# A change to a kernel

A Trainium2 kernel in raw Bass. Each change is traced through the code before it is run; then its result is given, and at the end why.

## The inputs

From the reference program:

~~~python
kernel_name = 'mk_dlrm_tower_d1_rec_r8_7a28a4'
~~~

The reference program's inputs, by name, type and shape:

~~~text
dense_ctx: float32 [512, 16]
ids: int32 [512, 26]
tbl_0: float32 [1250, 32]
tbl_1: float32 [125000, 32]
tbl_2: float32 [125000, 32]
tbl_3: float32 [1250, 32]
tbl_4: float32 [1000, 32]
tbl_5: float32 [1000, 32]
tbl_6: float32 [12500, 32]
tbl_7: float32 [12500, 32]
tbl_8: float32 [1250, 32]
tbl_9: float32 [1250, 32]
tbl_10: float32 [1250, 32]
tbl_11: float32 [1250, 32]
tbl_12: float32 [125000, 32]
tbl_13: float32 [1000, 32]
tbl_14: float32 [125000, 32]
tbl_15: float32 [1000, 32]
tbl_16: float32 [12500, 32]
tbl_17: float32 [12500, 32]
tbl_18: float32 [1250, 32]
tbl_19: float32 [1250, 32]
tbl_20: float32 [125000, 32]
tbl_21: float32 [125000, 32]
tbl_22: float32 [1250, 32]
tbl_23: float32 [125000, 32]
tbl_24: float32 [1000, 32]
tbl_25: float32 [1000, 32]
W_top1: float32 [272, 512]
b_top1: float32 [512]
W_top2: float32 [512, 256]
b_top2: float32 [256]
W_top3: float32 [256, 1]
L0_rec_W1: float32 [128, 26, 26]
L0_rec_b1: float32 [128]
L0_rec_W2: float32 [128, 128, 26]
L0_rec_b2: float32 [128]
~~~

## The kernel

This version passes the check below.

~~~python
from contextlib import ExitStack
import concourse.bass as bass
from concourse import mybir
F32 = mybir.dt.float32
U32 = mybir.dt.uint32
ALU = mybir.AluOpType
ACT = mybir.ActivationFunctionType
def dlrm_cin_tower(nc, dense_ctx, ids, tables, w_top1, b_top1, w_top2, b_top2, w_top3, w1, b1, w2, b2, out):
    P = 128
    BATCH, FIELDS = ids.shape
    K = tables[0].shape[1]
    H1, H2 = w1.shape[0], w2.shape[0]
    DENSE = dense_ctx.shape[1]
    TOP1, TOP2 = w_top2.shape
    TILES = BATCH // P
    QUADS = P // K
    BL = P // QUADS
    C = FIELDS // 2
    ND = C // 2 + 1
    WRAP = ND - 1
    LIN = C + WRAP
    PAIRS = ND * C
    ROWS = LIN + PAIRS
    COLS = FIELDS + 1
    GROUP = 4
    GROUPS = BL // GROUP
    EXT = 2 * C - 1
    CW = 2 * ROWS + 1
    MID1 = TOP1 // P
    MID2 = TOP2 // P
    CROSS = C * C
    PER_BANK = 512 // P
    assert (P, K, H1, H2) == (128, 32, 128, 128) and FIELDS == 2 * C and C % 2 == 1 and ROWS <= P
    with ExitStack() as ctx:
        def sb(name, shape, dt=F32):
            return ctx.enter_context(nc.sbuf_tensor(name, shape, dt))
        def bank(name):
            return ctx.enter_context(nc.psum_tensor(name, [P, 512], F32))
        def sem(name):
            return ctx.enter_context(nc.semaphore(name))
        ids_sb = sb("ids_sb", [P, TILES, FIELDS], U32)
        rows_sb = sb("rows_sb", [P, TILES, FIELDS * K])
        feat = sb("feat", [P, 2, 2, ROWS, BL])
        diag = sb("diag", [P, 2, BL, QUADS, COLS])
        mom = sb("mom", [ROWS, COLS, 2, P])
        coef = sb("coef", [P, FIELDS, CW])
        coefT = sb("coefT", [ROWS, FIELDS, 2, P])
        startup = feat[:, 1].rearrange("p c r b -> p (c r b)")
        w2_nat = startup[:, 0:H1 * FIELDS].rearrange("h (m l) -> h m l", l=FIELDS)
        w2T = startup[:, H1 * FIELDS:2 * H1 * FIELDS].rearrange("m (l h) -> m l h", l=FIELDS)
        w1_sb = sb("w1_sb", [P, FIELDS, FIELDS])
        w1s = sb("w1s", [P, CW])
        cross = sb("cross", [P, 2, EXT, C])
        bsum = sb("bsum", [P, 2, ROWS])
        bsumT = sb("bsumT", [ROWS, 2, P])
        w1T = sb("w1T", [ROWS, 2, P])
        crossT = sb("crossT", [C, C, P])
        ident = sb("ident", [P, P])
        bias_in = sb("bias_in", [P, 2])
        bias_z = sb("bias_z", [P, 2])
        dense_sb = sb("dense_sb", [P, TILES, DENSE])
        denseT = sb("denseT", [32, BATCH])
        wt1 = sb("wt1", [P, 2, TOP1])
        wt1d = sb("wt1d", [DENSE + 1, TOP1])
        wt2 = sb("wt2", [P, MID1, TOP2])
        wt3 = sb("wt3", [P, MID2])
        bt2 = sb("bt2", [P, MID2])
        z_sb = sb("z_sb", [P, 2, P])
        h1_sb = sb("h1_sb", [P, MID1 * P])
        h2_sb = sb("h2_sb", [P, MID2, P])
        y_sb = sb("y_sb", [1, BATCH])
        ring = [bank(f"ring{i}") for i in range(4)]
        z_ps = bank("z_ps")
        h1_ps = bank("h1_ps")
        h2_ps = bank("h2_ps")
        y_ps = bank("y_ps")
        s_ids = sem("s_ids")
        s_w1 = sem("s_w1")
        s_w2 = sem("s_w2")
        s_dense = sem("s_dense")
        s_top = sem("s_top")
        s_rows = [sem(f"s_rows{t}") for t in range(TILES)]
        s_zero = sem("s_zero")
        s_w1s = sem("s_w1s")
        s_w2T_pe = sem("s_w2T_pe")
        s_w2T = sem("s_w2T")
        s_own_pe = sem("s_own_pe")
        s_own = sem("s_own")
        s_other_pe = sem("s_other_pe")
        s_other = sem("s_other")
        s_bsum = sem("s_bsum")
        s_ct_pe = sem("s_ct_pe")
        s_ct_act = sem("s_ct_act")
        s_ct_dve = sem("s_ct_dve")
        s_dense_pe = sem("s_dense_pe")
        s_denseT = sem("s_denseT")
        s_fieldsT = sem("s_fieldsT")
        s_wrap = sem("s_wrap")
        s_pairs = sem("s_pairs")
        s_diag = sem("s_diag")
        s_mom_pe = sem("s_mom_pe")
        s_mom = sem("s_mom")
        s_z_pe = sem("s_z_pe")
        s_z = sem("s_z")
        s_h1_pe = sem("s_h1_pe")
        s_h1 = sem("s_h1")
        s_h2_pe = sem("s_h2_pe")
        s_h2 = sem("s_h2")
        s_y_pe = sem("s_y_pe")
        s_y = sem("s_y")
        s_out = sem("s_out")
        BANKS_W2T = -(-FIELDS // PER_BANK)
        OWN_PER_BANK = 2
        OTHER_PER_BANK = 3
        own_banks = [range(f, min(f + OWN_PER_BANK, FIELDS)) for f in range(0, FIELDS, OWN_PER_BANK)]
        other_banks = [range(f, min(f + OTHER_PER_BANK, FIELDS)) for f in range(0, FIELDS, OTHER_PER_BANK)]
        turns = [(coef[:, l, c * ROWS:(c + 1) * ROWS], ROWS, coefT[:, l, c, :])
                 for l in range(FIELDS) for c in range(2)]
        turn_banks = [(turns[n:n + PER_BANK], coefT[:, n // 2:n // 2 + PER_BANK // 2].rearrange(
            "r l c h -> r (l c h)")) for n in range(0, 2 * FIELDS, PER_BANK)]
        turn_banks.append(([(w1s[:, c * ROWS:(c + 1) * ROWS], ROWS, None) for c in range(2)],
                           w1T[:, :, :].rearrange("r c h -> r (c h)")))
        turn_banks.append(([(bsum[:, c, :], ROWS, None) for c in range(2)],
                           bsumT[:, :, :].rearrange("r c h -> r (c h)")))
        for l0 in range(0, C, PER_BANK):
            l1 = min(l0 + PER_BANK, C)
            turn_banks.append(([(cross[:, 0, WRAP:WRAP + C, l], C, None) for l in range(l0, l1)],
                               crossT[:, l0:l1, :].rearrange("i l h -> i (l h)")))
        def turned(eng, upto):
            eng.wait_ge(s_ct_act, (upto + 1) // 2)
            if upto // 2 > 0:
                eng.wait_ge(s_ct_dve, upto // 2)
        block = ctx.enter_context(nc.Block())
        @block.sync
        def _(sp):
            sp.dma_start(ids_sb[:, :, :], ids.bitcast(U32).rearrange("(t p) f -> p t f", p=P)).then_inc(s_ids, 16)
            sp.dma_start(w2_nat, w2).then_inc(s_w2, 16)
            sp.dma_start(w1_sb[:, :, :], w1).then_inc(s_w1, 16)
            with nc.allow_non_contiguous_dma(reason="a few hundred biases"):
                sp.dma_start(bias_in[:, 0:1], b1.rearrange("(p a) -> p a", a=1)).then_inc(s_w1, 16)
                sp.dma_start(bias_in[:, 1:2], b2.rearrange("(p a) -> p a", a=1)).then_inc(s_w1, 16)
                sp.dma_start(dense_sb[:, :, :], dense_ctx.rearrange("(t p) f -> p t f", p=P)).then_inc(s_dense, 16)
                sp.dma_start(wt1[:, :, :], w_top1[0:2 * P, :].rearrange("(c p) n -> p c n", p=P)).then_inc(s_top, 16)
                sp.dma_start(wt1d[0:DENSE, :], w_top1[2 * P:2 * P + DENSE, :]).then_inc(s_top, 16)
                sp.dma_start(wt1d[DENSE:DENSE + 1, :], b_top1.rearrange("(a n) -> a n", a=1)).then_inc(s_top, 16)
                sp.dma_start(wt2[:, :, :], w_top2.rearrange("(c p) n -> p c n", p=P)).then_inc(s_top, 16)
                sp.dma_start(wt3[:, :], w_top3.rearrange("(c p) a -> p (c a)", p=P)).then_inc(s_top, 16)
                sp.dma_start(bt2[:, :], b_top2.rearrange("(c p) -> p c", p=P)).then_inc(s_top, 16)
            sp.wait_ge(s_y, 1)
            sp.dma_start(out.rearrange("b a -> a b"), y_sb[:, :]).then_inc(s_out, 16)
            sp.wait_ge(s_out, 16)
        @block.gpsimd
        def _(pool):
            nc.gpsimd.memset(ident[:, :], 0.0).then_inc(s_zero, 1)
            pool.wait_ge(s_zero, 1)
            nc.gpsimd.affine_select(out=ident[:, :], in_=ident[:, :], compare_op=ALU.not_equal, fill=1.0, base=0,
                                    pattern=[[-1, P]], channel_multiplier=1).then_inc(s_zero, 1)
            pool.wait_ge(s_ids, 16)
            for t in range(TILES):
                for f in range(FIELDS):
                    nc.gpsimd.indirect_dma_start(
                        rows_sb[:, t, f * K:(f + 1) * K], None, tables[f],
                        bass.IndirectOffsetOnAxis(ap=ids_sb[:, t, f:f + 1], axis=0)).then_inc(s_rows[t], 16)
        @block.scalar
        def _(act):
            def copy_diag(t):
                act.wait_ge(s_fieldsT, t + 1)
                if t == 0:
                    act.wait_ge(s_w1s, 2)
                if t >= 2:
                    act.wait_ge(s_mom_pe, 2 * GROUPS * (t - 1))
                for q in range(QUADS):
                    src = feat[q * K:(q + 1) * K, t % 2, :, 0:C, :]
                    dst = diag[q * K:(q + 1) * K, t % 2, :, q, 0:FIELDS].rearrange("p b (c i) -> p c i b", c=2)
                    nc.scalar.copy(dst, src).then_inc(s_diag, 1)
            def copy_moments(t):
                for n in range(2 * GROUPS):
                    c, g = divmod(n, GROUPS)
                    act.wait_ge(s_mom_pe, 2 * GROUPS * t + n + 1)
                    if n == 0 and t >= 1:
                        act.wait_ge(s_z_pe, t)
                    src = ring[n % 4][0:ROWS, 0:GROUP * QUADS * COLS].rearrange(
                        "r (b q l) -> r b q l", b=GROUP, q=QUADS)
                    dst = mom[:, :, c, :].rearrange("r l (q g b) -> r g b q l", q=QUADS, b=GROUP)[:, g]
                    nc.scalar.copy(dst, src).then_inc(s_mom, 1)
            def copy_z(t):
                act.wait_ge(s_z_pe, t + 1)
                if t >= 1:
                    act.wait_ge(s_h1_pe, t)
                for n in range(2):
                    nc.scalar.activation(z_sb[:, n, :], z_ps[:, n * P:(n + 1) * P], ACT.Identity,
                                         bias=bias_z[:, n:n + 1]).then_inc(s_z, 1)
            for n in range(BANKS_W2T):
                f0, f1 = n * PER_BANK, min((n + 1) * PER_BANK, FIELDS)
                act.wait_ge(s_w2T_pe, n + 1)
                nc.scalar.copy(w2T[:, f0:f1, :].rearrange("m l h -> m (l h)"),
                               ring[n % 4][:, 0:(f1 - f0) * P]).then_inc(s_w2T, 1)
            for n, fs in enumerate(own_banks):
                act.wait_ge(s_own_pe, n + 1)
                nc.scalar.copy(coef[:, fs[0]:fs[-1] + 1, :].rearrange("h l r -> h (l r)"),
                               ring[n % 4][:, 0:len(fs) * CW]).then_inc(s_own, 1)
            copy_diag(0)
            copy_moments(0)
            for n, (group, dst) in enumerate(turn_banks):
                if n % 2 == 0:
                    act.wait_ge(s_ct_pe, n + 1)
                    nc.scalar.copy(dst, ring[n % 4][0:group[0][1], 0:len(group) * P]).then_inc(s_ct_act, 1)
            for t in range(1, TILES):
                copy_diag(t)
                if t == 1:
                    act.wait_ge(s_w1s, 3)
                copy_z(t - 1)
                copy_moments(t)
            copy_z(TILES - 1)
        @block.vector
        def _(dve):
            nc.vector.memset(w1s[:, :], 0.0).then_inc(s_w1s, 1)
            nc.vector.memset(diag[:, :, :, :, :].rearrange("p u b q l -> p (u b q l)"), 0.0)
            nc.vector.memset(bsum[:, :, :], 0.0)
            nc.vector.memset(denseT[:, :], 1.0).then_inc(s_w1s, 1)
            dve.wait_ge(s_w1s, 2)
            for u in range(2):
                for q in range(QUADS):
                    last = nc.vector.memset(diag[q * K:(q + 1) * K, u, :, q, FIELDS], 1.0)
            dve.wait_ge(s_w1, 48)
            nc.vector.tensor_scalar(bias_z[:, :], bias_in[:, :], float(K), None, ALU.mult).then_inc(s_w1s, 1)
            pairs = w1s[:, 0:2 * ROWS].rearrange("m (c r) -> m c r", c=2)[:, :, LIN:ROWS].rearrange(
                "m c (d i) -> m d c i", d=ND)
            for c in range(2):
                for d in range(ND):
                    for i0, i1 in ((0, C - d), (C - d, C)):
                        if i0 == i1:
                            continue
                        j0 = (i0 + d) % C
                        n = i1 - i0
                        whole = w1_sb[:, :, :].rearrange("m i j -> m (i j)")
                        a = (c * C + i0) * FIELDS + c * C + j0
                        b = (c * C + j0) * FIELDS + c * C + i0
                        ij = whole[:, a:a + (n - 1) * (FIELDS + 1) + 1:FIELDS + 1]
                        ji = whole[:, b:b + (n - 1) * (FIELDS + 1) + 1:FIELDS + 1]
                        dst = pairs[:, d, c, i0:i1]
                        if d == 0:
                            nc.vector.tensor_copy(dst, ij)
                        else:
                            nc.vector.tensor_tensor(dst, ij, ji, ALU.add)
                x = slice(c * C, (c + 1) * C)
                y = slice((1 - c) * C, (2 - c) * C)
                nc.vector.tensor_tensor(cross[:, c, WRAP:WRAP + C, :], w1_sb[:, x, y],
                                        w1_sb[:, y, x].rearrange("m j i -> m i j"), ALU.add).then_inc(s_w1s, 1)
            nc.vector.tensor_copy(w1s[:, 2 * ROWS:CW], bias_in[:, 0:1]).then_inc(s_w1s, 1)
            dve.wait_ge(s_w1s, 5)
            for c in range(2):
                nc.vector.tensor_copy(cross[:, c, 0:WRAP, :], cross[:, c, C:C + WRAP, :])
                nc.vector.tensor_copy(cross[:, c, WRAP + C:EXT, :], cross[:, c, WRAP:2 * WRAP, :]).then_inc(s_w1s, 1)
            dve.wait_ge(s_dense_pe, 1)
            nc.vector.tensor_copy(denseT[0:DENSE, :], y_ps[0:DENSE, 0:BATCH]).then_inc(s_denseT, 1)
            def transpose_fields(t):
                dve.wait_ge(s_rows[t], 16 * FIELDS)
                if t == 1:
                    dve.wait_ge(s_other_pe, len(other_banks))
                if t >= 2:
                    dve.wait_ge(s_mom_pe, 2 * GROUPS * (t - 1))
                    dve.wait_ge(s_diag, QUADS * (t - 1))
                for c in range(2):
                    last = nc.vector.transpose(feat[:, t % 2, c, 0:C, :].rearrange("p i b -> p (i b)"),
                                               rows_sb[:, t, c * C * K:(c + 1) * C * K])
                last.then_inc(s_fieldsT, 1)
                dve.wait_ge(s_fieldsT, t + 1)
                nc.vector.tensor_copy(feat[:, t % 2, :, C:LIN, :], feat[:, t % 2, :, 0:WRAP, :]).then_inc(s_wrap, 1)
                dve.wait_ge(s_wrap, t + 1)
                for c in range(2):
                    f = feat[:, t % 2, c].rearrange("p r b -> p (r b)")
                    one = f[:, 0:C * BL].unsqueeze(1).to_broadcast([P, ND, C * BL])
                    dst = f[:, LIN * BL:ROWS * BL].rearrange("p (d ib) -> p d ib", d=ND)
                    win = f[:, 0:C * BL].unsqueeze(1)
                    two = bass.AP(win.tensor, win.offset, [list(win.ap[0]), [BL, ND], [1, C * BL]])
                    nc.vector.tensor_tensor(dst, one, two, ALU.mult).then_inc(s_pairs, 1)
            def relu1(t):
                dve.wait_ge(s_h1_pe, t + 1)
                if t >= 1:
                    dve.wait_ge(s_h2_pe, t)
                nc.vector.tensor_scalar(h1_sb[:, :], h1_ps[:, 0:MID1 * P], 0.0, None, ALU.max).then_inc(s_h1, 1)
            def relu2(t):
                dve.wait_ge(s_h2_pe, t + 1)
                if t >= 1:
                    dve.wait_ge(s_y_pe, t)
                for m in range(MID2):
                    nc.vector.tensor_scalar(h2_sb[:, m, :], h2_ps[:, m * P:(m + 1) * P], bt2[:, m:m + 1], 0.0,
                                            ALU.add, ALU.max).then_inc(s_h2, 1)
            for n, fs in enumerate(other_banks):
                dve.wait_ge(s_other_pe, n + 1)
                if n == 0:
                    dve.wait_ge(s_own, len(own_banks))
                for k, f in enumerate(fs):
                    c, a = divmod(f, C)
                    got = ring[n % 4][:, k * CROSS:(k + 1) * CROSS].rearrange("h (u l) -> h u l", u=C)
                    ls = slice((1 - c) * C, (2 - c) * C)
                    table = coef[:, ls, c * ROWS + LIN:(c + 1) * ROWS].rearrange("h l r -> h r l")
                    parts = [(table[:, a:a + C * (ND - 1) + 1:C, :], got[:, WRAP:, :])]
                    down = min(WRAP, a)
                    if down:
                        r0 = (C - 1) * 1 + a
                        parts.append((table[:, r0:r0 + (C - 1) * (down - 1) + 1:C - 1, :],
                                      got[:, WRAP - 1 - (down - 1):WRAP, :][:, ::-1, :]))
                    if down < WRAP:
                        r0 = (C - 1) * (down + 1) + C + a
                        cnt = WRAP - down
                        parts.append((table[:, r0:r0 + (C - 1) * (cnt - 1) + 1:C - 1, :],
                                      got[:, 0:cnt, :][:, ::-1, :]))
                    for dst, src in parts:
                        last = nc.vector.tensor_tensor(dst, dst, src, ALU.add)
                    last.then_inc(s_other, 1)
                    dve.wait_ge(s_other, f + 1)
            for c in range(2):
                last = nc.vector.tensor_copy(bsum[:, c, 0:C], coef[:, c * C:(c + 1) * C, 2 * ROWS])
            last.then_inc(s_bsum, 1)
            transpose_fields(0)
            for n, (group, dst) in enumerate(turn_banks):
                if n % 2 == 1:
                    dve.wait_ge(s_ct_pe, n + 1)
                    nc.vector.tensor_copy(dst, ring[n % 4][0:group[0][1], 0:len(group) * P]).then_inc(s_ct_dve, 1)
            for t in range(1, TILES):
                transpose_fields(t)
                if t == 1:
                    dve.wait_ge(s_top, 96)
                relu1(t - 1)
                relu2(t - 1)
            relu1(TILES - 1)
            relu2(TILES - 1)
            dve.wait_ge(s_y_pe, TILES)
            nc.vector.tensor_copy(y_sb[:, :], y_ps[0:1, 0:BATCH]).then_inc(s_y, 1)
        @block.tensor
        def _(pe):
            pe.wait_ge(s_zero, 2)
            pe.wait_ge(s_w2, 16)
            for n in range(BANKS_W2T):
                if n >= 4:
                    pe.wait_ge(s_w2T, n - 3)
                for k, f in enumerate(range(n * PER_BANK, min((n + 1) * PER_BANK, FIELDS))):
                    last = nc.tensor.transpose(ring[n % 4][:, k * P:(k + 1) * P], w2_nat[:, :, f], ident[:, :])
                last.then_inc(s_w2T_pe, 1)
            pe.wait_ge(s_dense, 16)
            for t in range(TILES):
                last = nc.tensor.transpose(y_ps[0:DENSE, t * P:(t + 1) * P], dense_sb[:, t, :], ident[:, :])
            last.then_inc(s_dense_pe, 1)
            pe.wait_ge(s_w2T, BANKS_W2T)
            pe.wait_ge(s_w1s, 6)
            for n, fs in enumerate(own_banks):
                if n >= 4:
                    pe.wait_ge(s_own, n - 3)
                for k, f in enumerate(fs):
                    last = nc.tensor.matmul(ring[n % 4][:, k * CW:(k + 1) * CW], w2T[:, f, :], w1s[:, :],
                                            start=True, stop=True)
                last.then_inc(s_own_pe, 1)
            pe.wait_ge(s_own, len(own_banks))
            pe.wait_ge(s_w1s, 8)
            for n, fs in enumerate(other_banks):
                if n >= 4:
                    pe.wait_ge(s_other, OTHER_PER_BANK * (n - 3))
                for k, f in enumerate(fs):
                    c, a = divmod(f, C)
                    last = nc.tensor.matmul(ring[n % 4][:, k * CROSS:(k + 1) * CROSS], w2T[:, f, :],
                                            cross[:, c, a:a + C, :].rearrange("m x l -> m (x l)"),
                                            start=True, stop=True)
                last.then_inc(s_other_pe, 1)
            pe.wait_ge(s_other, FIELDS)
            def moments(t):
                pe.wait_ge(s_diag, QUADS * (t + 1))
                for n in range(2 * GROUPS):
                    c, g = divmod(n, GROUPS)
                    pe.wait_ge(s_pairs, 2 * t + c + 1)
                    if n >= 4 or t >= 1:
                        pe.wait_ge(s_mom, 2 * GROUPS * t + n - 3)
                    for b in range(GROUP):
                        s = g * GROUP + b
                        last = nc.tensor.matmul(ring[n % 4][0:ROWS, b * QUADS * COLS:(b + 1) * QUADS * COLS],
                                                feat[:, t % 2, c, :, s],
                                                diag[:, t % 2, s].rearrange("p q l -> p (q l)"),
                                                start=True, stop=True)
                    last.then_inc(s_mom_pe, 1)
            def contract(t):
                pe.wait_ge(s_mom, 2 * GROUPS * (t + 1))
                if t >= 1:
                    pe.wait_ge(s_z, 2 * t)
                z1 = [(w1T[:, c, :], mom[:, FIELDS, c, :]) for c in range(2)]
                z1 += [(crossT[:, l, :], mom[0:C, C + l, 0, :]) for l in range(C)]
                z2 = [(bsumT[:, c, :], mom[:, FIELDS, c, :]) for c in range(2)]
                z2 += [(coefT[:, l, c, :], mom[:, l, c, :]) for l in range(FIELDS) for c in range(2)]
                for n, terms in enumerate((z1, z2)):
                    for k, (w, m) in enumerate(terms):
                        last = nc.tensor.matmul(z_ps[:, n * P:(n + 1) * P], w, m,
                                                start=(k == 0), stop=(k == len(terms) - 1))
                last.then_inc(s_z_pe, 1)
            def mlp(t):
                if t == 0:
                    pe.wait_ge(s_top, 96)
                    pe.wait_ge(s_denseT, 1)
                pe.wait_ge(s_z, 2 * (t + 1))
                if t >= 1:
                    pe.wait_ge(s_h1, t)
                for m in range(MID1):
                    terms = [(wt1[:, n, m * P:(m + 1) * P], z_sb[:, n, :]) for n in range(2)]
                    terms.append((wt1d[:, m * P:(m + 1) * P], denseT[0:DENSE + 1, t * P:(t + 1) * P]))
                    for k, (w, x) in enumerate(terms):
                        last = nc.tensor.matmul(h1_ps[:, m * P:(m + 1) * P], w, x, start=(k == 0), stop=(k == 2))
                last.then_inc(s_h1_pe, 1)
                pe.wait_ge(s_h1, t + 1)
                if t >= 1:
                    pe.wait_ge(s_h2, MID2 * t)
                for m in range(MID2):
                    for k in range(MID1):
                        last = nc.tensor.matmul(h2_ps[:, m * P:(m + 1) * P], wt2[:, k, m * P:(m + 1) * P],
                                                h1_sb[:, k * P:(k + 1) * P], start=(k == 0), stop=(k == MID1 - 1))
                last.then_inc(s_h2_pe, 1)
                pe.wait_ge(s_h2, MID2 * (t + 1))
                for m in range(MID2):
                    last = nc.tensor.matmul(y_ps[0:1, t * P:(t + 1) * P], wt3[:, m:m + 1], h2_sb[:, m, :],
                                            start=(m == 0), stop=(m == MID2 - 1))
                last.then_inc(s_y_pe, 1)
            moments(0)
            pe.wait_ge(s_mom, 2 * GROUPS)
            pe.wait_ge(s_bsum, 1)
            for n, (group, dst) in enumerate(turn_banks):
                if n >= 4:
                    pe.wait_ge(s_ct_act if n % 2 == 0 else s_ct_dve, (n - 4) // 2 + 1)
                for k, (src, rows, _) in enumerate(group):
                    last = nc.tensor.transpose(ring[n % 4][0:rows, k * P:(k + 1) * P], src, ident[:, :])
                last.then_inc(s_ct_pe, 1)
            turned(pe, len(turn_banks))
            contract(0)
            for t in range(1, TILES):
                moments(t)
                mlp(t - 1)
                contract(t)
            mlp(TILES - 1)
_TABLES = [f"tbl_{i}" for i in range(26)]
_INS = ["dense_ctx", "ids", *_TABLES, "W_top1", "b_top1", "W_top2", "b_top2", "W_top3",
        "L0_rec_W1", "L0_rec_b1", "L0_rec_W2", "L0_rec_b2"]
def kernel(**inputs):
    import numpy as _np
    import concourse.bacc as _bacc
    from concourse import mybir as _mybir
    from concourse.bass_utils import run_bass_kernel_spmd as _run
    nc = _bacc.Bacc("TRN2", target_bir_lowering=False, num_devices=1)
    arrays, args = {}, {}
    for name in _INS:
        a = _np.ascontiguousarray(inputs[name])
        arrays[f"in_{name}_dram"] = a
        args[name] = nc.dram_tensor(f"in_{name}_dram", a.shape, _mybir.dt.from_np(a.dtype), kind="ExternalInput").ap()
    batch = inputs["ids"].shape[0]
    out = nc.dram_tensor("out_0_dram", (batch, 1), _mybir.dt.float32, kind="ExternalOutput").ap()
    dlrm_cin_tower(nc, args["dense_ctx"], args["ids"], [args[n] for n in _TABLES], args["W_top1"], args["b_top1"],
                   args["W_top2"], args["b_top2"], args["W_top3"], args["L0_rec_W1"], args["L0_rec_b1"],
                   args["L0_rec_W2"], args["L0_rec_b2"], out)
    r = _run(nc, [arrays], core_ids=[0])
    return r.results[0]["out_0_dram"]
~~~

## The check

Each version is built for the chip and then run in the instruction-level simulator with its race detector on. The run must end, and the outputs must be finite and agree with the reference within bounds. A version can fail by a data race, a semaphore race, a deadlock, NaN or inf, wrong values, a read of memory that it has not written, or a refusal by the build. The simulator fills memory that was never written with NaN and refuses most reads of bytes that still belong to an earlier tile. The race detector takes semaphore waits and drains, with what follows from them, as order. Queue order serves between TensorE's matmuls and transposes, except in the row-tile case below; on another engine it does not order a compute instruction's write after an earlier compute instruction's read, whatever the distance. It also counts as data races, when nothing orders them, two engines on one PSUM bank and 32-partition quadrant, reads included; two matmuls from different row tiles of one tiling mode into one bank and quadrant; and two Pool instructions in which different Q7 cores both read or both write the same 16 partitions, the cores being counted from each operand's start partition. A wait on an engine's compute instruction covers its earlier compute instructions. Most reads of SBUF or PSUM bytes last written under another tensor's name are refused, padding included.

## Change 1, to the kernel above

~~~diff
--- before.py
+++ after.py
@@ -18,14 +18,16 @@
     C = FIELDS // 2
     ND = C // 2 + 1
     WRAP = ND - 1
-    LIN = C + WRAP
     PAIRS = ND * C
-    ROWS = LIN + PAIRS
+    LIN = -(-PAIRS // 32) * 32
+    ROWS = LIN + C
+    HALF = P // 2
     COLS = FIELDS + 1
     GROUP = 4
     GROUPS = BL // GROUP
     EXT = 2 * C - 1
-    CW = 2 * ROWS + 1
+    CW = 2 * PAIRS + 1
+    XG = -(-C // QUADS)
     MID1 = TOP1 // P
     MID2 = TOP2 // P
     CROSS = C * C
@@ -40,21 +42,26 @@
             return ctx.enter_context(nc.semaphore(name))
         ids_sb = sb("ids_sb", [P, TILES, FIELDS], U32)
         rows_sb = sb("rows_sb", [P, TILES, FIELDS * K])
-        feat = sb("feat", [P, 2, 2, ROWS, BL])
+        feat = sb("feat", [P, 2, 2, ROWS + WRAP, BL])
         diag = sb("diag", [P, 2, BL, QUADS, COLS])
-        mom = sb("mom", [ROWS, COLS, 2, P])
+        mom_x = sb("mom_x", [ROWS, 2, C + 1, P])
+        mom_s = sb("mom_s", [P, C, P])
+        mom_l = sb("mom_l", [P, XG, P])
         coef = sb("coef", [P, FIELDS, CW])
-        coefT = sb("coefT", [ROWS, FIELDS, 2, P])
+        stack = sb("stack", [P, C, 2, HALF])
+        coef_x = sb("coef_x", [PAIRS, 2, C, P])
+        coef_s = sb("coef_s", [P, C, P])
         startup = feat[:, 1].rearrange("p c r b -> p (c r b)")
         w2_nat = startup[:, 0:H1 * FIELDS].rearrange("h (m l) -> h m l", l=FIELDS)
         w2T = startup[:, H1 * FIELDS:2 * H1 * FIELDS].rearrange("m (l h) -> m l h", l=FIELDS)
         w1_sb = sb("w1_sb", [P, FIELDS, FIELDS])
         w1s = sb("w1s", [P, CW])
         cross = sb("cross", [P, 2, EXT, C])
-        bsum = sb("bsum", [P, 2, ROWS])
-        bsumT = sb("bsumT", [ROWS, 2, P])
-        w1T = sb("w1T", [ROWS, 2, P])
-        crossT = sb("crossT", [C, C, P])
+        cross_l = sb("cross_l", [P, XG * QUADS, 32])
+        bsum = sb("bsum", [P, P])
+        bsumT = sb("bsumT", [P, P])
+        w1T = sb("w1T", [PAIRS, 2, P])
+        crossT = sb("crossT", [P, XG, P])
         ident = sb("ident", [P, P])
         bias_in = sb("bias_in", [P, 2])
         bias_z = sb("bias_z", [P, 2])
@@ -70,10 +77,10 @@
         h2_sb = sb("h2_sb", [P, MID2, P])
         y_sb = sb("y_sb", [1, BATCH])
         ring = [bank(f"ring{i}") for i in range(4)]
-        z_ps = bank("z_ps")
+        z_ps = [bank(f"z{n + 1}_ps") for n in range(2)]
         h1_ps = bank("h1_ps")
         h2_ps = bank("h2_ps")
-        y_ps = bank("y_ps")
+        y_ps = h2_ps[0:1, MID2 * P:(MID2 + 1) * P]
         s_ids = sem("s_ids")
         s_w1 = sem("s_w1")
         s_w2 = sem("s_w2")
@@ -89,6 +96,9 @@
         s_other_pe = sem("s_other_pe")
         s_other = sem("s_other")
         s_bsum = sem("s_bsum")
+        s_fold = sem("s_fold")
+        s_gap = sem("s_gap")
+        s_lin = sem("s_lin")
         s_ct_pe = sem("s_ct_pe")
         s_ct_act = sem("s_ct_act")
         s_ct_dve = sem("s_ct_dve")
@@ -114,18 +124,45 @@
         OTHER_PER_BANK = 3
         own_banks = [range(f, min(f + OWN_PER_BANK, FIELDS)) for f in range(0, FIELDS, OWN_PER_BANK)]
         other_banks = [range(f, min(f + OTHER_PER_BANK, FIELDS)) for f in range(0, FIELDS, OTHER_PER_BANK)]
-        turns = [(coef[:, l, c * ROWS:(c + 1) * ROWS], ROWS, coefT[:, l, c, :])
-                 for l in range(FIELDS) for c in range(2)]
-        turn_banks = [(turns[n:n + PER_BANK], coefT[:, n // 2:n // 2 + PER_BANK // 2].rearrange(
-            "r l c h -> r (l c h)")) for n in range(0, 2 * FIELDS, PER_BANK)]
-        turn_banks.append(([(w1s[:, c * ROWS:(c + 1) * ROWS], ROWS, None) for c in range(2)],
-                           w1T[:, :, :].rearrange("r c h -> r (c h)")))
-        turn_banks.append(([(bsum[:, c, :], ROWS, None) for c in range(2)],
-                           bsumT[:, :, :].rearrange("r c h -> r (c h)")))
+        flat = lambda ap: ap.rearrange("r l h -> r (l h)")
+        turn_banks = []
+        for c in range(2):
+            for l0 in range(0, C, PER_BANK):
+                l1 = min(l0 + PER_BANK, C)
+                turn_banks.append(([coef[:, (1 - c) * C + l, c * PAIRS:(c + 1) * PAIRS] for l in range(l0, l1)], PAIRS,
+                                   flat(coef_x[:, c, l0:l1, :])))
         for l0 in range(0, C, PER_BANK):
             l1 = min(l0 + PER_BANK, C)
-            turn_banks.append(([(cross[:, 0, WRAP:WRAP + C, l], C, None) for l in range(l0, l1)],
-                               crossT[:, l0:l1, :].rearrange("i l h -> i (l h)")))
+            turn_banks.append(([stack[:, l].rearrange("h c r -> h (c r)") for l in range(l0, l1)], P,
+                               flat(coef_s[:, l0:l1, :])))
+        turn_banks.append(([w1s[:, c * PAIRS:(c + 1) * PAIRS] for c in range(2)], PAIRS, flat(w1T[:, :, :])))
+        turn_banks.append(([cross_l[:, g * QUADS:(g + 1) * QUADS, :].rearrange("m j i -> m (j i)")
+                            for g in range(XG)], P, flat(crossT[:, :, :])))
+        turn_banks.append(([bsum[:, :]], P, bsumT[:, :]))
+        folds = []
+        def other_name(d, s):
+            down, up = (s, d - s) if s <= d else (C - s, s - d)
+            if s <= d:
+                names = [(down, 0, d), (up, s, 0)]
+            else:
+                names = [(up, d, 0), (down, s, d)]
+            return sorted(names, key=lambda n: n[0])
+        for d in range(HALF // C, ND):
+            for s in range(C):
+                for i in range(C):
+                    if d * C + i < HALF:
+                        continue
+                    d2, shift, l_shift = next(n for n in other_name(d, s) if n[0] * C + (i + n[1]) % C < HALF)
+                    folds.append((d, s, i, d2, (i + shift) % C, (i + l_shift) % C))
+        fold_steps = []
+        for d, s, i, d2, i2, l2 in folds:
+            src, dst = ((i + s) % C, d * C + i), (l2, d2 * C + i2)
+            if fold_steps:
+                s0, t0, n, key = fold_steps[-1]
+                if key == (d, s, d2) and src == (s0[0] + n, s0[1] + n) and dst == (t0[0] + n, t0[1] + n):
+                    fold_steps[-1] = (s0, t0, n + 1, key)
+                    continue
+            fold_steps.append((src, dst, 1, (d, s, d2)))
         def turned(eng, upto):
             eng.wait_ge(s_ct_act, (upto + 1) // 2)
             if upto // 2 > 0:
@@ -146,7 +183,7 @@
                 sp.dma_start(wt2[:, :, :], w_top2.rearrange("(c p) n -> p c n", p=P)).then_inc(s_top, 16)
                 sp.dma_start(wt3[:, :], w_top3.rearrange("(c p) a -> p (c a)", p=P)).then_inc(s_top, 16)
                 sp.dma_start(bt2[:, :], b_top2.rearrange("(c p) -> p c", p=P)).then_inc(s_top, 16)
-            sp.wait_ge(s_y, 1)
+            sp.wait_ge(s_y, TILES)
             sp.dma_start(out.rearrange("b a -> a b"), y_sb[:, :]).then_inc(s_out, 16)
             sp.wait_ge(s_out, 16)
         @block.gpsimd
@@ -166,7 +203,7 @@
             def copy_diag(t):
                 act.wait_ge(s_fieldsT, t + 1)
                 if t == 0:
-                    act.wait_ge(s_w1s, 2)
+                    act.wait_ge(s_zero, 4)
                 if t >= 2:
                     act.wait_ge(s_mom_pe, 2 * GROUPS * (t - 1))
                 for q in range(QUADS):
@@ -179,16 +216,22 @@
                     act.wait_ge(s_mom_pe, 2 * GROUPS * t + n + 1)
                     if n == 0 and t >= 1:
                         act.wait_ge(s_z_pe, t)
-                    src = ring[n % 4][0:ROWS, 0:GROUP * QUADS * COLS].rearrange(
-                        "r (b q l) -> r b q l", b=GROUP, q=QUADS)
-                    dst = mom[:, :, c, :].rearrange("r l (q g b) -> r g b q l", q=QUADS, b=GROUP)[:, g]
-                    nc.scalar.copy(dst, src).then_inc(s_mom, 1)
+                        act.wait_ge(s_lin, t)
+                    src = ring[n % 4][:, 0:GROUP * QUADS * COLS].rearrange("r (b q l) -> r b q l", b=GROUP, q=QUADS)
+                    samples = lambda ap: ap.rearrange("r l (q g b) -> r g b q l", q=QUADS, b=GROUP)[:, g]
+                    if c == 0:
+                        nc.scalar.copy(samples(mom_x[:, 0]), src[0:ROWS, :, :, C:COLS])
+                    else:
+                        nc.scalar.copy(samples(mom_x[:, 1, 0:C]), src[0:ROWS, :, :, 0:C])
+                        nc.scalar.copy(samples(mom_x[:, 1, C:C + 1]), src[0:ROWS, :, :, FIELDS:COLS])
+                    nc.scalar.copy(samples(mom_s[c * HALF:(c + 1) * HALF]),
+                                   src[0:HALF, :, :, c * C:(c + 1) * C]).then_inc(s_mom, 1)
             def copy_z(t):
                 act.wait_ge(s_z_pe, t + 1)
                 if t >= 1:
                     act.wait_ge(s_h1_pe, t)
                 for n in range(2):
-                    nc.scalar.activation(z_sb[:, n, :], z_ps[:, n * P:(n + 1) * P], ACT.Identity,
+                    nc.scalar.activation(z_sb[:, n, :], z_ps[n][:, 0:P], ACT.Identity,
                                          bias=bias_z[:, n:n + 1]).then_inc(s_z, 1)
             for n in range(BANKS_W2T):
                 f0, f1 = n * PER_BANK, min((n + 1) * PER_BANK, FIELDS)
@@ -201,59 +244,61 @@
                                ring[n % 4][:, 0:len(fs) * CW]).then_inc(s_own, 1)
             copy_diag(0)
             copy_moments(0)
-            for n, (group, dst) in enumerate(turn_banks):
+            for n, (group, rows, dst) in enumerate(turn_banks):
                 if n % 2 == 0:
                     act.wait_ge(s_ct_pe, n + 1)
-                    nc.scalar.copy(dst, ring[n % 4][0:group[0][1], 0:len(group) * P]).then_inc(s_ct_act, 1)
+                    nc.scalar.copy(dst, ring[n % 4][0:rows, 0:len(group) * P]).then_inc(s_ct_act, 1)
             for t in range(1, TILES):
                 copy_diag(t)
                 if t == 1:
-                    act.wait_ge(s_w1s, 3)
+                    act.wait_ge(s_w1s, 1)
                 copy_z(t - 1)
                 copy_moments(t)
             copy_z(TILES - 1)
         @block.vector
         def _(dve):
-            nc.vector.memset(w1s[:, :], 0.0).then_inc(s_w1s, 1)
-            nc.vector.memset(diag[:, :, :, :, :].rearrange("p u b q l -> p (u b q l)"), 0.0)
-            nc.vector.memset(bsum[:, :, :], 0.0)
-            nc.vector.memset(denseT[:, :], 1.0).then_inc(s_w1s, 1)
-            dve.wait_ge(s_w1s, 2)
+            nc.vector.memset(diag[:, :, :, :, :].rearrange("p u b q l -> p (u b q l)"), 0.0).then_inc(s_zero, 1)
+            dve.wait_ge(s_zero, 3)
             for u in range(2):
                 for q in range(QUADS):
                     last = nc.vector.memset(diag[q * K:(q + 1) * K, u, :, q, FIELDS], 1.0)
+            last.then_inc(s_zero, 1)
             dve.wait_ge(s_w1, 48)
             nc.vector.tensor_scalar(bias_z[:, :], bias_in[:, :], float(K), None, ALU.mult).then_inc(s_w1s, 1)
-            pairs = w1s[:, 0:2 * ROWS].rearrange("m (c r) -> m c r", c=2)[:, :, LIN:ROWS].rearrange(
-                "m c (d i) -> m d c i", d=ND)
+            whole = w1_sb[:, :, :].rearrange("m i j -> m (i j)")
+            clique_step = C * (FIELDS + 1)
+            def diagonal(i0, j0, n):
+                at = whole[:, i0 * FIELDS + j0:].unsqueeze(1)
+                return bass.AP(at.tensor, at.offset, [list(at.ap[0]), [clique_step, 2], [FIELDS + 1, n]])
+            for d in range(ND):
+                for i0, i1 in ((0, C - d), (C - d, C)):
+                    if i0 == i1:
+                        continue
+                    j0 = (i0 + d) % C
+                    dst = w1s[:, 0:2 * PAIRS].rearrange("m (c r) -> m c r", c=2)[:, :, d * C + i0:d * C + i1]
+                    if d == 0:
+                        nc.vector.tensor_copy(dst, diagonal(i0, j0, i1 - i0))
+                    else:
+                        nc.vector.tensor_tensor(dst, diagonal(i0, j0, i1 - i0), diagonal(j0, i0, i1 - i0), ALU.add)
+            nc.vector.tensor_copy(w1s[:, 2 * PAIRS:CW], bias_in[:, 0:1]).then_inc(s_w1s, 1)
             for c in range(2):
-                for d in range(ND):
-                    for i0, i1 in ((0, C - d), (C - d, C)):
-                        if i0 == i1:
-                            continue
-                        j0 = (i0 + d) % C
-                        n = i1 - i0
-                        whole = w1_sb[:, :, :].rearrange("m i j -> m (i j)")
-                        a = (c * C + i0) * FIELDS + c * C + j0
-                        b = (c * C + j0) * FIELDS + c * C + i0
-                        ij = whole[:, a:a + (n - 1) * (FIELDS + 1) + 1:FIELDS + 1]
-                        ji = whole[:, b:b + (n - 1) * (FIELDS + 1) + 1:FIELDS + 1]
-                        dst = pairs[:, d, c, i0:i1]
-                        if d == 0:
-                            nc.vector.tensor_copy(dst, ij)
-                        else:
-                            nc.vector.tensor_tensor(dst, ij, ji, ALU.add)
                 x = slice(c * C, (c + 1) * C)
                 y = slice((1 - c) * C, (2 - c) * C)
                 nc.vector.tensor_tensor(cross[:, c, WRAP:WRAP + C, :], w1_sb[:, x, y],
                                         w1_sb[:, y, x].rearrange("m j i -> m i j"), ALU.add).then_inc(s_w1s, 1)
-            nc.vector.tensor_copy(w1s[:, 2 * ROWS:CW], bias_in[:, 0:1]).then_inc(s_w1s, 1)
-            dve.wait_ge(s_w1s, 5)
+            dve.wait_ge(s_w1s, 4)
             for c in range(2):
                 nc.vector.tensor_copy(cross[:, c, 0:WRAP, :], cross[:, c, C:C + WRAP, :])
                 nc.vector.tensor_copy(cross[:, c, WRAP + C:EXT, :], cross[:, c, WRAP:2 * WRAP, :]).then_inc(s_w1s, 1)
+            nc.vector.memset(cross_l[:, :, :], 0.0)
+            nc.vector.memset(bsum[:, :], 0.0)
+            nc.vector.memset(mom_l[:, :, :], 0.0)
+            nc.vector.memset(denseT[:, :], 1.0).then_inc(s_w1s, 1)
+            nc.vector.memset(feat[:, 0, :, PAIRS:LIN, :], 0.0).then_inc(s_gap, 1)
+            dve.wait_ge(s_w1s, 7)
+            nc.vector.tensor_copy(cross_l[:, 0:C, 0:C], cross[:, 0, WRAP:WRAP + C, :].rearrange("m i l -> m l i"))
             dve.wait_ge(s_dense_pe, 1)
-            nc.vector.tensor_copy(denseT[0:DENSE, :], y_ps[0:DENSE, 0:BATCH]).then_inc(s_denseT, 1)
+            nc.vector.tensor_copy(denseT[0:DENSE, :], h1_ps[0:DENSE, 0:BATCH]).then_inc(s_denseT, 1)
             def transpose_fields(t):
                 dve.wait_ge(s_rows[t], 16 * FIELDS)
                 if t == 1:
@@ -261,20 +306,33 @@
                 if t >= 2:
                     dve.wait_ge(s_mom_pe, 2 * GROUPS * (t - 1))
                     dve.wait_ge(s_diag, QUADS * (t - 1))
+                if t == 1:
+                    nc.vector.memset(feat[:, 1, :, PAIRS:LIN, :], 0.0).then_inc(s_gap, 1)
                 for c in range(2):
-                    last = nc.vector.transpose(feat[:, t % 2, c, 0:C, :].rearrange("p i b -> p (i b)"),
+                    last = nc.vector.transpose(feat[:, t % 2, c, LIN:ROWS, :].rearrange("p i b -> p (i b)"),
                                                rows_sb[:, t, c * C * K:(c + 1) * C * K])
                 last.then_inc(s_fieldsT, 1)
                 dve.wait_ge(s_fieldsT, t + 1)
-                nc.vector.tensor_copy(feat[:, t % 2, :, C:LIN, :], feat[:, t % 2, :, 0:WRAP, :]).then_inc(s_wrap, 1)
+                nc.vector.tensor_copy(feat[:, t % 2, :, ROWS:ROWS + WRAP, :],
+                                      feat[:, t % 2, :, LIN:LIN + WRAP, :]).then_inc(s_wrap, 1)
                 dve.wait_ge(s_wrap, t + 1)
                 for c in range(2):
                     f = feat[:, t % 2, c].rearrange("p r b -> p (r b)")
-                    one = f[:, 0:C * BL].unsqueeze(1).to_broadcast([P, ND, C * BL])
-                    dst = f[:, LIN * BL:ROWS * BL].rearrange("p (d ib) -> p d ib", d=ND)
-                    win = f[:, 0:C * BL].unsqueeze(1)
-                    two = bass.AP(win.tensor, win.offset, [list(win.ap[0]), [BL, ND], [1, C * BL]])
-                    nc.vector.tensor_tensor(dst, one, two, ALU.mult).then_inc(s_pairs, 1)
+                    one = f[:, LIN * BL:ROWS * BL].unsqueeze(1)
+                    two = bass.AP(one.tensor, one.offset, [list(one.ap[0]), [BL, ND], [1, C * BL]])
+                    dst = f[:, 0:PAIRS * BL].rearrange("p (d ib) -> p d ib", d=ND)
+                    nc.vector.tensor_tensor(dst, one.to_broadcast([P, ND, C * BL]), two, ALU.mult).then_inc(s_pairs, 1)
+            def copy_lin(t):
+                dve.wait_ge(s_mom, 2 * GROUPS * (t + 1))
+                if t >= 1:
+                    dve.wait_ge(s_z_pe, t)
+                for j in range(QUADS):
+                    n = len(range(j, C, QUADS))
+                    nc.vector.tensor_copy(mom_l[32 * j:32 * j + C, 0:n, :], mom_x[LIN:ROWS, 0, j:C:QUADS, :])
+                for c in range(2):
+                    q = 32 * (1 + c)
+                    last = nc.vector.tensor_copy(mom_l[q:q + C, XG - 1, :], mom_x[LIN:ROWS, c, C, :])
+                last.then_inc(s_lin, 1)
             def relu1(t):
                 dve.wait_ge(s_h1_pe, t + 1)
                 if t >= 1:
@@ -295,7 +353,7 @@
                     c, a = divmod(f, C)
                     got = ring[n % 4][:, k * CROSS:(k + 1) * CROSS].rearrange("h (u l) -> h u l", u=C)
                     ls = slice((1 - c) * C, (2 - c) * C)
-                    table = coef[:, ls, c * ROWS + LIN:(c + 1) * ROWS].rearrange("h l r -> h r l")
+                    table = coef[:, ls, c * PAIRS:(c + 1) * PAIRS].rearrange("h l r -> h r l")
                     parts = [(table[:, a:a + C * (ND - 1) + 1:C, :], got[:, WRAP:, :])]
                     down = min(WRAP, a)
                     if down:
@@ -312,23 +370,46 @@
                     last.then_inc(s_other, 1)
                     dve.wait_ge(s_other, f + 1)
             for c in range(2):
-                last = nc.vector.tensor_copy(bsum[:, c, 0:C], coef[:, c * C:(c + 1) * C, 2 * ROWS])
+                q = 32 * (1 + c)
+                last = nc.vector.tensor_copy(bsum[:, q:q + C], coef[:, c * C:(c + 1) * C, 2 * PAIRS])
             last.then_inc(s_bsum, 1)
+            def steps(ap, clique_step, step, n):
+                return bass.AP(ap.tensor, ap.offset, [list(ap.ap[0]), [clique_step, 2], [step, n]])
+            def fold():
+                rows = lambda c: coef[:, c * C:(c + 1) * C, c * PAIRS:c * PAIRS + HALF]
+                for c in range(2):
+                    last = nc.vector.tensor_copy(stack[:, :, c, :], rows(c))
+                last.then_inc(s_fold, 1)
+                dve.wait_ge(s_fold, 1)
+                before = None
+                done = 1
+                for (l1, r1), (l2, r2), n, key in fold_steps:
+                    if before is not None and key != before:
+                        dve.wait_ge(s_fold, done)
+                    before = key
+                    dst = steps(stack[:, l2, 0, r2:], HALF, 2 * HALF + 1, n)
+                    src = steps(coef[:, l1, r1:], C * CW + PAIRS, CW + 1, n)
+                    nc.vector.tensor_tensor(dst, dst, src, ALU.add).then_inc(s_fold, 1)
+                    done += 1
+            fold()
             transpose_fields(0)
-            for n, (group, dst) in enumerate(turn_banks):
+            for n, (group, rows, dst) in enumerate(turn_banks):
                 if n % 2 == 1:
                     dve.wait_ge(s_ct_pe, n + 1)
-                    nc.vector.tensor_copy(dst, ring[n % 4][0:group[0][1], 0:len(group) * P]).then_inc(s_ct_dve, 1)
+                    nc.vector.tensor_copy(dst, ring[n % 4][0:rows, 0:len(group) * P]).then_inc(s_ct_dve, 1)
+            copy_lin(0)
+            def finish(t):
+                relu1(t)
+                relu2(t)
+                dve.wait_ge(s_y_pe, t + 1)
+                nc.vector.tensor_copy(y_sb[:, t * P:(t + 1) * P], y_ps).then_inc(s_y, 1)
             for t in range(1, TILES):
                 transpose_fields(t)
                 if t == 1:
                     dve.wait_ge(s_top, 96)
-                relu1(t - 1)
-                relu2(t - 1)
-            relu1(TILES - 1)
-            relu2(TILES - 1)
-            dve.wait_ge(s_y_pe, TILES)
-            nc.vector.tensor_copy(y_sb[:, :], y_ps[0:1, 0:BATCH]).then_inc(s_y, 1)
+                finish(t - 1)
+                copy_lin(t)
+            finish(TILES - 1)
         @block.tensor
         def _(pe):
             pe.wait_ge(s_zero, 2)
@@ -341,10 +422,10 @@
                 last.then_inc(s_w2T_pe, 1)
             pe.wait_ge(s_dense, 16)
             for t in range(TILES):
-                last = nc.tensor.transpose(y_ps[0:DENSE, t * P:(t + 1) * P], dense_sb[:, t, :], ident[:, :])
+                last = nc.tensor.transpose(h1_ps[0:DENSE, t * P:(t + 1) * P], dense_sb[:, t, :], ident[:, :])
             last.then_inc(s_dense_pe, 1)
             pe.wait_ge(s_w2T, BANKS_W2T)
-            pe.wait_ge(s_w1s, 6)
+            pe.wait_ge(s_w1s, 2)
             for n, fs in enumerate(own_banks):
                 if n >= 4:
                     pe.wait_ge(s_own, n - 3)
@@ -353,7 +434,7 @@
                                             start=True, stop=True)
                 last.then_inc(s_own_pe, 1)
             pe.wait_ge(s_own, len(own_banks))
-            pe.wait_ge(s_w1s, 8)
+            pe.wait_ge(s_w1s, 6)
             for n, fs in enumerate(other_banks):
                 if n >= 4:
                     pe.wait_ge(s_other, OTHER_PER_BANK * (n - 3))
@@ -366,6 +447,8 @@
             pe.wait_ge(s_other, FIELDS)
             def moments(t):
                 pe.wait_ge(s_diag, QUADS * (t + 1))
+                if t <= 1:
+                    pe.wait_ge(s_gap, t + 1)
                 for n in range(2 * GROUPS):
                     c, g = divmod(n, GROUPS)
                     pe.wait_ge(s_pairs, 2 * t + c + 1)
@@ -374,7 +457,7 @@
                     for b in range(GROUP):
                         s = g * GROUP + b
                         last = nc.tensor.matmul(ring[n % 4][0:ROWS, b * QUADS * COLS:(b + 1) * QUADS * COLS],
-                                                feat[:, t % 2, c, :, s],
+                                                feat[:, t % 2, c, 0:ROWS, s],
                                                 diag[:, t % 2, s].rearrange("p q l -> p (q l)"),
                                                 start=True, stop=True)
                     last.then_inc(s_mom_pe, 1)
@@ -382,14 +465,17 @@
                 pe.wait_ge(s_mom, 2 * GROUPS * (t + 1))
                 if t >= 1:
                     pe.wait_ge(s_z, 2 * t)
-                z1 = [(w1T[:, c, :], mom[:, FIELDS, c, :]) for c in range(2)]
-                z1 += [(crossT[:, l, :], mom[0:C, C + l, 0, :]) for l in range(C)]
-                z2 = [(bsumT[:, c, :], mom[:, FIELDS, c, :]) for c in range(2)]
-                z2 += [(coefT[:, l, c, :], mom[:, l, c, :]) for l in range(FIELDS) for c in range(2)]
-                for n, terms in enumerate((z1, z2)):
+                z1 = [(w1T[:, c, :], mom_x[0:PAIRS, c, C, :]) for c in range(2)]
+                z2 = [(coef_x[:, c, l, :], mom_x[0:PAIRS, c, l, :]) for c in range(2) for l in range(C)]
+                z2 += [(coef_s[:, l, :], mom_s[:, l, :]) for l in range(C)]
+                lin1 = [(crossT[:, g, :], mom_l[:, g, :]) for g in range(XG)]
+                lin2 = [(bsumT[:, :], mom_l[:, XG - 1, :])]
+                for n, terms, linear in ((0, z1, False), (1, z2, False), (0, lin1, True), (1, lin2, True)):
+                    if linear:
+                        pe.wait_ge(s_lin, t + 1)
                     for k, (w, m) in enumerate(terms):
-                        last = nc.tensor.matmul(z_ps[:, n * P:(n + 1) * P], w, m,
-                                                start=(k == 0), stop=(k == len(terms) - 1))
+                        last = nc.tensor.matmul(z_ps[n][:, 0:P], w, m, start=(k == 0 and not linear),
+                                                stop=(k == len(terms) - 1 and linear))
                 last.then_inc(s_z_pe, 1)
             def mlp(t):
                 if t == 0:
@@ -406,7 +492,7 @@
                 last.then_inc(s_h1_pe, 1)
                 pe.wait_ge(s_h1, t + 1)
                 if t >= 1:
-                    pe.wait_ge(s_h2, MID2 * t)
+                    pe.wait_ge(s_y, t)
                 for m in range(MID2):
                     for k in range(MID1):
                         last = nc.tensor.matmul(h2_ps[:, m * P:(m + 1) * P], wt2[:, k, m * P:(m + 1) * P],
@@ -414,16 +500,17 @@
                 last.then_inc(s_h2_pe, 1)
                 pe.wait_ge(s_h2, MID2 * (t + 1))
                 for m in range(MID2):
-                    last = nc.tensor.matmul(y_ps[0:1, t * P:(t + 1) * P], wt3[:, m:m + 1], h2_sb[:, m, :],
+                    last = nc.tensor.matmul(y_ps, wt3[:, m:m + 1], h2_sb[:, m, :],
                                             start=(m == 0), stop=(m == MID2 - 1))
                 last.then_inc(s_y_pe, 1)
             moments(0)
             pe.wait_ge(s_mom, 2 * GROUPS)
             pe.wait_ge(s_bsum, 1)
-            for n, (group, dst) in enumerate(turn_banks):
+            pe.wait_ge(s_fold, 1 + len(fold_steps))
+            for n, (group, rows, dst) in enumerate(turn_banks):
                 if n >= 4:
                     pe.wait_ge(s_ct_act if n % 2 == 0 else s_ct_dve, (n - 4) // 2 + 1)
-                for k, (src, rows, _) in enumerate(group):
+                for k, src in enumerate(group):
                     last = nc.tensor.transpose(ring[n % 4][0:rows, k * P:(k + 1) * P], src, ident[:, :])
                 last.then_inc(s_ct_pe, 1)
             turned(pe, len(turn_banks))
~~~

### Trace

1. The diff, hunk by hunk, for FIELDS=26, C=13, K=32.
 - Constants: ND=7, WRAP=6, PAIRS=91, LIN=96, ROWS=109, HALF=64, CW=183, XG=4.
 - SBUF: `feat` now has ROWS + WRAP rows; `mom` splits into `mom_x`, `mom_s`, `mom_l`; `coefT` becomes `stack`, `coef_x`, `coef_s`; `cross_l` is new; `bsum`, `bsumT`, `w1T`, `crossT` are reshaped.
 - PSUM: `z_ps` becomes two banks and `y_ps` a slice of `h2_ps`.
 - Semaphores: `s_fold`, `s_gap`, `s_lin` are new.
 - `turn_banks` is rebuilt and `fold_steps` is computed.
 - Sync: waits `s_y` at TILES.
 - Scalar: `copy_diag(0)` waits `s_zero` at 4; `copy_moments` writes `mom_x` and `mom_s` and waits `s_lin`.
 - Vector: the `diag` memset and the ones memset now increment `s_zero`; `s_w1s` is renumbered; gap memsets, `copy_lin`, `fold` and `finish` are added.
 - Tensor: wait values are renumbered, `contract` has linear terms last, `mlp` waits `s_y`.

2. Space. Bytes per partition: `feat` rises from 56320 to 58880; the moments fall from 27648 to 14336+6656+2048=23040; `coef` falls from 22984 to 19032; `coefT` at 26624 becomes 6656+13312+6656=26624; `crossT` falls from 6656 to 2048 while `cross_l` adds 2048. The total shrinks. PSUM holds 4 ring banks, 2 z, h1 and h2, so 8.

3. `s_w1s`, incremented only by Vector: `bias_z` 1, bias column of `w1s` 2, `cross` 3 and 4, extensions 5 and 6, `denseT` memset 7. PE waits 2 before the own matmuls, after all `w1s` columns 0:183 are written, and 6 before the other matmuls. Scalar waits 1 for `bias_z`. Vector waits 4 before extending and 7 before overwriting parts of `cross_l` and `denseT`. These agree.

4. `s_zero`. Before the change only Pool incremented it. The Pool lines are unchanged: `nc.gpsimd.memset(ident[:, :], 0.0).then_inc(s_zero, 1)`, `pool.wait_ge(s_zero, 1)`, then `affine_select(...).then_inc(s_zero, 1)`. Vector now begins with `nc.vector.memset(diag...).then_inc(s_zero, 1)`, which waits for nothing. Can Pool's wait at 1 be met by the wrong increment? Both memsets start at time zero on separate engines. If the `diag` memset ends first, the value is 1 with the Pool memset still running, and the wait passes. The Trainium skill (architecture page) says that engines run in parallel and synchronise only through semaphores, so nothing places Pool's increment first. The race detector takes semaphore waits and drains as order, so Pool's queue order does not replace that wait.

5. The same counter at PE: `pe.wait_ge(s_zero, 2)` guards the first transposes with `ident`. Value 2 is reached by the Pool memset plus the `diag` memset, without `affine_select`. The other wait there, `s_w2` at 16, concerns only the DMA of `w2_nat`. So `ident` can be read while it is being written. `dve.wait_ge(s_zero, 3)` does need all three increments, and Scalar's wait at 4 all four, so those two close. The waits at 1 and 2 do not.

6. Does a later line restore the order for the first transposes? Vector's wait at 3 gates Vector only; PE does not hear of it before `s_w1s`, which it waits for after the w2T and dense transposes. The gap stays open.

7. `feat` gap rows 91 to 95. The set 0 memset increments `s_gap` to 1; the set 1 memset stands after the `s_other_pe` wait that frees `w2T`, and takes it to 2. `moments(0)` waits 1 and `moments(1)` waits 2. The wrap rows 109 to 114 are written before the pairs product reads them. Both close.

8. `copy_lin`: sources begin at partition 96, destinations at 0, 32, 64 and 96, with 13 rows. Counts per quadrant are 4, 3, 3, 3, so slot 3 of quadrants 32 and 64 is free for the field sums. Remaining bytes were set to 0 by the memset, ordered by the wait at 7. The rewrite at t waits `s_z_pe` t, and Scalar's rewrite of `mom_x` waits `s_lin` t.

9. `contract`: z1 and z2 have separate banks, so the linear matmuls with start false add to sums whose first matmul had start. `s_lin` at t+1 is produced by `copy_lin(t)`; Vector runs `finish(t-1)` before it and PE runs `mlp(t-1)` before `contract(t)`, so there is no cycle.

10. `y_ps` shares the `h2_ps` bank. PE waits `s_h2` at MID2*(t+1) before writing y, and `s_y` at t before the next h2, so Vector's reads are ordered. The dense transposes in `h1_ps` are read before `s_denseT`, for which `mlp(0)` waits.

11. Turn banks: 4+4+4 for coefficients and 3 more, 15 in all; even indices give 8 Scalar copies, odd ones 7 Vector copies, matching `turned`. The fold's sources in `coef` are settled by Vector's `s_own` wait, its writes by `s_fold` at 1+len(fold_steps) before PE reads `stack`.

12. Weighing: the only fault found is `s_zero` shared by Pool and Vector, where waits at 1 and 2 can be met by differing increments. That ambiguity holds whatever the timing; the unordered access to `ident` follows from it. The forecast is a semaphore race, with a data race on `ident` as the alternative report.

Verdict before the run: it fails with a semaphore race (chance of passing: 4 in 100).

### Result

The version failed with a semaphore race.

~~~text
SemaphoreRace: Pool (I-73) waits for semaphore $109 s_zero >= 1, which can be met by Pool (I-69) (incremented it to 1) and also by DVE (I-716) (incremented it to 2): on hardware the wait may pass after either.
~~~

## Trying a fix

Steps 4 and 5 found the reported fault: Pool (I-69) and DVE (I-716) both raise s_zero, so Pool (I-73)'s wait at >= 1 accepts either, as does the PE wait at 2. Vector needs its own counter. Separately, copy_diag still reads rows 0:C, although the raw fields now stand in LIN:ROWS; it must read those.

~~~diff
--- before.py
+++ after.py
@@ -89,4 +89,5 @@
         s_rows = [sem(f"s_rows{t}") for t in range(TILES)]
         s_zero = sem("s_zero")
+        s_ones = sem("s_ones")
         s_w1s = sem("s_w1s")
         s_w2T_pe = sem("s_w2T_pe")
@@ -204,9 +205,9 @@
                 act.wait_ge(s_fieldsT, t + 1)
                 if t == 0:
-                    act.wait_ge(s_zero, 4)
+                    act.wait_ge(s_ones, 2)
                 if t >= 2:
                     act.wait_ge(s_mom_pe, 2 * GROUPS * (t - 1))
                 for q in range(QUADS):
-                    src = feat[q * K:(q + 1) * K, t % 2, :, 0:C, :]
+                    src = feat[q * K:(q + 1) * K, t % 2, :, LIN:ROWS, :]
                     dst = diag[q * K:(q + 1) * K, t % 2, :, q, 0:FIELDS].rearrange("p b (c i) -> p c i b", c=2)
                     nc.scalar.copy(dst, src).then_inc(s_diag, 1)
@@ -258,10 +259,10 @@
         @block.vector
         def _(dve):
-            nc.vector.memset(diag[:, :, :, :, :].rearrange("p u b q l -> p (u b q l)"), 0.0).then_inc(s_zero, 1)
-            dve.wait_ge(s_zero, 3)
+            nc.vector.memset(diag[:, :, :, :, :].rearrange("p u b q l -> p (u b q l)"), 0.0).then_inc(s_ones, 1)
+            dve.wait_ge(s_ones, 1)
             for u in range(2):
                 for q in range(QUADS):
                     last = nc.vector.memset(diag[q * K:(q + 1) * K, u, :, q, FIELDS], 1.0)
-            last.then_inc(s_zero, 1)
+            last.then_inc(s_ones, 1)
             dve.wait_ge(s_w1, 48)
             nc.vector.tensor_scalar(bias_z[:, :], bias_in[:, :], float(K), None, ALU.mult).then_inc(s_w1s, 1)
~~~

With s_zero raised by Pool alone, 1 means the memset and 2 the affine_select. On s_ones, 1 orders the zeros before the ones and 2 releases Scalar. Reading LIN:ROWS gives diag the raw fields, complete at s_fieldsT, and avoids Vector's later product writes. One semaphore is added and no memory. The fold arithmetic and the bank sharing recount cleanly, so the remaining risk is a build limit or an overlooked index. Chance of passing: 88 in 100.

The patched version passed the check.

The run confirms that the patched version passes; it was not run on a chip. The patch cures the reported fault: Pool alone raises `s_zero`, Vector alone raises `s_ones`, and both old waits regain their meaning. It also drops Vector's needless wait for Pool, and gives up no overlap and no part of the change. The `LIN:ROWS` hunk was not tested alone, so it rests on the code. The code shows no other place to mend.

## Why change 1 failed

The rule: for a wait for at least a count, an increment that the wait did not count, but that could meet it in place of one it counted, must be ordered after the wait or after the increments that the wait counted. Vector's first increment of `s_zero` is ordered after neither for Pool's wait at 1. Before the change only Pool incremented `s_zero`, and `diag` was signalled through `s_w1s`, which Vector alone incremented, so each count had one meaning.

A chip could be harmed: the engines run in parallel, synchronised only by semaphores, so PE could transpose with an unfinished `ident` (not run).

The read in `copy_diag` is a separate fault that no run reported. Its rule is that a wait on an engine's compute instruction covers that engine's compute writes up to it, and not the writes that follow. Before the change, `transpose_fields` wrote rows `0:C` and `copy_diag` read the same rows after `s_fieldsT`.

The trace in hindsight. Step 4 decided it and holds. Step 5's wait at 2 is the same defect and is gone in the patched version.

The trace missed a second fault. `copy_diag` still reads `feat[..., 0:C, :]`, while `transpose_fields` now writes the fields to `LIN:ROWS`, 96 to 108. Rows 0 to 12 receive pair products, which the `s_fieldsT` wait does not cover. Step 12's "only fault found" is therefore incomplete; the patched version reads `LIN:ROWS`. The first result settles the doubt over `s_zero` and says nothing of this read.

To carry over. When a change adds an increment from another engine to an existing semaphore, recheck every old wait on it for values that the new increment can supply. When rows of a buffer move, follow every reader, including those in lines that the diff leaves untouched.
